# A change to a kernel

A Trainium2 kernel in Tile for eight cores. Each change is traced through the code before it is run; then its result is given, and at the end why.

## The inputs

From the reference program:

~~~python
kernel_name = 'mk_conv_attn_hybrid_d2_conv_nchw256_r2_1ec99b'
~~~

The reference program's inputs, by name, type and shape, before any split over the cores:

~~~text
x: bfloat16 [32, 128, 32, 32]
L0_conv_Wq: bfloat16 [128, 128]
L0_conv_bq: bfloat16 [128]
L0_conv_Wk: bfloat16 [128, 128]
L0_conv_bk: bfloat16 [128]
L0_conv_Wv: bfloat16 [128, 128]
L0_conv_bv: bfloat16 [128]
L1_attn_in_proj_w: bfloat16 [2, 512, 128]
L1_attn_conv_w: bfloat16 [2, 256, 4]
L1_attn_conv_b: bfloat16 [2, 256]
L1_attn_x_proj_w: bfloat16 [2, 48, 256]
L1_attn_dt_proj_w: bfloat16 [2, 256, 16]
L1_attn_dt_proj_b: bfloat16 [2, 256]
L1_attn_A_log: bfloat16 [2, 256, 16]
L1_attn_Dp: bfloat16 [2, 256]
L1_attn_out_proj_w: bfloat16 [2, 128, 256]
L1_attn_ln_g: bfloat16 [128]
L1_attn_ln_b: bfloat16 [128]
L1_attn_w1: bfloat16 [256, 128]
L1_attn_b1: bfloat16 [256]
L1_attn_w2: bfloat16 [128, 256]
L1_attn_b2: bfloat16 [128]
L1_ffn_attention_mask: bfloat16 [8, 1, 1, 2048]
L1_ffn_wr: bfloat16 [128, 1]
L1_ffn_br: bfloat16 [1]
L1_ffn_w1: bfloat16 [128, 512]
L1_ffn_b1: bfloat16 [512]
L1_ffn_w2: bfloat16 [512, 128]
L1_ffn_b2: bfloat16 [128]
~~~

## The kernel

This version passes the check below.

~~~python
import numpy as np
import concourse.bass as bass
from concourse import mybir
from concourse.kernels.custom_comms.mesh import tile_mesh_allgather_device
F32 = mybir.dt.float32
BF = mybir.dt.bfloat16
ALU = mybir.AluOpType
AF = mybir.ActivationFunctionType
AX = mybir.AxisListType
GROUPS = [list(range(8))]
NB = 4
L = 1024
DS = 16
KK = 511
NDG = 2
RING = 6
def input_shard_spec():
    return {"x": (("core_a", "core_b", "hbm"), None, None, None)}
def kernel(tc, ins, outs):
    nc = tc.nc
    V, S, G, SY = nc.vector, nc.scalar, nc.gpsimd, nc.sync
    PSUM = bass.MemoryType.PSUM
    out = outs[0]
    import contextlib
    with contextlib.ExitStack() as es:
        cp = es.enter_context(tc.tile_pool(name="const", bufs=1))
        bp = es.enter_context(tc.tile_pool(name="batch", bufs=2))
        wp = es.enter_context(tc.tile_pool(name="work", bufs=1))
        po = es.enter_context(tc.tile_pool(name="po", bufs=2, space=PSUM))
        early = tc.tile_pool(name="early", bufs=1, space=PSUM)
        pe_ = early.__enter__()
        cur = {"pool": pe_, "tag": "w", "bufs": 2}
        def use(pool, tag, bufs):
            cur.update(pool=pool, tag=tag, bufs=bufs)
        def o_f():
            return cur["pool"].tile([128, 512], F32, name="o", tag=cur["tag"], bufs=cur["bufs"])
        def o_b():
            return cur["pool"].tile([128, 8, 128], BF, name="ob", tag=cur["tag"], bufs=cur["bufs"])
        BASE = "natural_log_exp_and_others"
        S.preload_act_table_set(BASE)
        act = S.activation
        cols = {"n": 0.0}
        raw_matmul, raw_transpose = nc.tensor.matmul, nc.tensor.transpose
        class PEng:
            def matmul(self, out, lhsT, rhs, **k):
                cols["n"] += out.free_size() * lhsT.shape[0] / 128.0
                return raw_matmul(out, lhsT=lhsT, rhs=rhs, **k)
            def transpose(self, out, a, b):
                cols["n"] += out.shape[-1]
                return raw_transpose(out, a, b)
        T = PEng()
        def cpy(dst, src):
            return act(dst, src, AF.Copy)
        def load_x(b):
            xb = wp.tile([128, L], BF, name="xb")
            SY.dma_start(out=xb[:], in_=ins["x"][b].rearrange("c h w -> c (h w)"))
            return xb
        xb0 = load_x(0)
        rr = {"n": 0}
        def dma(out, in_):
            rr["n"] += 1
            (SY if rr["n"] % 2 else S).dma_start(out=out, in_=in_)
        eye = np.eye(128, dtype=np.float32)
        tab = nc.inline_tensor(
            np.concatenate([eye, eye - 1.0 / 128.0, np.full((128, 128), 1.0 / 128.0, np.float32), np.ones((128, 128), np.float32)], axis=1),
            name="tab_mats",
        )
        mats = cp.tile([128, 4, 128], BF, name="mats")
        G.dma_start(out=mats[:].rearrange("p a b -> p (a b)"), in_=tab[:, :])
        zeros = cp.tile([128, 128], BF, name="zeros")
        V.memset(zeros[:], 0.0)
        zero = zeros[:]
        ident, cent, avg, ones = (mats[:, i, :] for i in range(4))
        def col(name, ap, k, eng=None):
            raw = cp.tile([128, k], BF, name=name + "_r")
            dma(raw[:], ap)
            t = cp.tile([128, k], F32, name=name)
            V.tensor_copy(t[:], raw[:])
            return t
        def colv(name, vec, k):
            return col(name, vec.rearrange("(k p) -> p k", p=128), k)
        def nat(name, ap, shape, tag=None):
            t = wp.tile(shape, BF, name=name, tag=tag) if tag else cp.tile(shape, BF, name=name)
            dma(t[:], ap)
            return t
        def transposed(dst, srcs, eng=None):
            i = 0
            while i < len(srcs):
                n = min(8, len(srcs) - i)
                o = o_b()
                for k in range(n):
                    rows = srcs[i + k].shape[0]
                    cols = srcs[i + k].shape[1]
                    T.transpose(o[:cols, k, :rows], srcs[i + k], ident[:rows, :rows])
                cpy(dst[:, i:i + n, :], o[:dst.shape[0], :n, :dst.shape[2]])
                i += n
        cdd = [nc.dram_tensor(f"cdd{i}", [16, 1024], BF) for i in range(4)]
        gin = [nc.dram_tensor(f"gin{i}", [128, 1024], BF) for i in range(NB)]
        gout = [nc.dram_tensor(f"gout{i}", [8, 128, 1024], BF) for i in range(NB)]
        wqkv_n = wp.tile([128, 3, 128], BF, name="wqkv_n", tag="hs", bufs=4)
        for i, k in enumerate(("Wq", "Wk", "Wv")):
            dma(wqkv_n[:, i, :], ins["L0_conv_" + k][:, :])
        wqkv = cp.tile([128, 3, 128], BF, name="wqkv")
        transposed(wqkv, [wqkv_n[:, i, :] for i in range(3)])
        bq = colv("bq", ins["L0_conv_bq"][:], 1)
        bk = colv("bk", ins["L0_conv_bk"][:], 1)
        bv = colv("bv", ins["L0_conv_bv"][:], 1)
        bqs = cp.tile([128, 1], F32, name="bqs")
        SC = float(128 ** -0.5)
        V.tensor_scalar(bqs[:], bq[:], SC, None, op0=ALU.mult)
        eps = cp.tile([128, 1], F32, name="eps")
        V.memset(eps[:], 1e-5)
        W = {}
        def w(name, shape, dt=BF):
            W[name] = cp.tile(shape, dt, name=name)
            return W[name]
        def scaled(dst, r):
            for t in range(2):
                for k in range(4):
                    G.tensor_scalar(dst[:, t * 4 + k, :], inp_n[:, r * 4 + t, :], convw[:, r * 2 + t, k:k + 1], None, op0=ALU.mult)
        inp_n = nat("inp_n", ins["L1_attn_in_proj_w"][:, :, :].rearrange("r (k p) c -> p (r k) c", p=128), [128, 8, 128], tag="x2f")
        cwr = cp.tile([128, 4, 4], BF, name="cwr")
        for r in range(2):
            dma(out=cwr[:, 2 * r:2 * r + 2, :], in_=ins["L1_attn_conv_w"][r].rearrange("(k p) c -> p k c", p=128))
        xp_n = nat("xp_n", ins["L1_attn_x_proj_w"][:, :, :].rearrange("r e d -> e r d"), [48, 2, 256], tag="yg1")
        dt_n = wp.tile([128, 4, 16], BF, name="dt_n", tag="yg2")
        alog = cp.tile([128, 4, 16], BF, name="alog")
        for r in range(2):
            dma(out=dt_n[:, 2 * r:2 * r + 2, :], in_=ins["L1_attn_dt_proj_w"][r].rearrange("(k p) c -> p k c", p=128))
            dma(out=alog[:, 2 * r:2 * r + 2, :], in_=ins["L1_attn_A_log"][r].rearrange("(k p) c -> p k c", p=128))
        centf = cp.tile([128, 128], F32, name="centf")
        dma(out=centf[:], in_=tab[:, 128:256])
        convb = col("convb", ins["L1_attn_conv_b"][:, :].rearrange("r (k p) -> p (r k)", p=128), 4)
        dtb = col("dtb", ins["L1_attn_dt_proj_b"][:, :].rearrange("r (k p) -> p (r k)", p=128), 4)
        convw = cp.tile([128, 4, 4], F32, name="convw")
        V.tensor_copy(convw[:], cwr[:])
        cws0 = wp.tile([128, 8, 128], BF, name="cws0", tag="E")
        scaled(cws0, 0)
        cw = cp.tile([128, 16, 128], BF, name="cw")
        zw = cp.tile([128, 4, 128], BF, name="zw")
        xpw = cp.tile([128, 4, 48], BF, name="xpw")
        dtw = cp.tile([16, 4, 128], BF, name="dtw")
        aneg = cp.tile([128, 4, 16], F32, name="aneg")
        dgd = [nc.dram_tensor(f"dgd{i}", [128, 8, 1024], BF) for i in range(NDG)]
        ddp = cp.tile([128, 4, 128], BF, name="ddp")
        mask = cp.tile([128, 64], BF, name="mask")
        V.tensor_tensor(mask[:], mats[:, 0, 0:64], mats[:, 0, 64:128], op=ALU.add)
        def prep_a():
            yield
            transposed(xpw, [xp_n[:, r, t * 128:(t + 1) * 128] for r in range(2) for t in range(2)])
            act(aneg[:], alog[:], AF.Exp)
            V.tensor_scalar(aneg[:], aneg[:], -1.0, None, op0=ALU.mult)
            yield
            transposed(dtw, [dt_n[:, i, :] for i in range(4)])
            yield
            transposed(cw[:, 0:8, :], [cws0[:, i, :] for i in range(8)])
            yield
        def prep_b():
            zt = wp.tile([128, 1024], BF, name="zt", tag="t1")
            V.memset(zt[:], 0.0)
            for i in range(NDG):
                SY.dma_start(out=dgd[i][:, :, :], in_=zt[:].unsqueeze(1).to_broadcast([128, 8, 1024]))
            dpc = col("dpc", ins["L1_attn_Dp"][:, :].rearrange("r (k p) -> p (r k)", p=128), 4)
            for i in range(4):
                G.tensor_scalar(ddp[:, i, :], ident, dpc[:, i:i + 1], None, op0=ALU.mult)
            cws1 = wp.tile([128, 8, 128], BF, name="cws1", tag="E")
            scaled(cws1, 1)
            W["cws1"] = cws1
            transposed(zw, [inp_n[:, r * 4 + 2 + t, :] for r in range(2) for t in range(2)])
            yield
        def prep_c():
            transposed(cw[:, 8:16, :], [W["cws1"][:, i, :] for i in range(8)])
            yield
        def prep_d():
            identf = w("identf", [128, 128], F32)
            dma(out=identf[:], in_=tab[:, 0:128])
            brr = cp.tile([128, 1], BF, name="brr")
            dma(out=brr[:], in_=ins["L1_ffn_br"][:].partition_broadcast(128))
            nt = np.zeros((128, 1024 + 896), np.float32)
            for p in range(128):
                nt[p, : 896 + p] = -1e-30
            ntab = nc.inline_tensor(nt, name="tab_tri")
            G.dma_start(out=w("negtri", [128, 1920])[:], in_=ntab[:, :])
            op_n = nat("op_n", ins["L1_attn_out_proj_w"][:, :, :].rearrange("r c d -> c r d"), [128, 2, 256], tag="yg2")
            w1_n = nat("w1_n", ins["L1_attn_w1"][:, :].rearrange("(k p) c -> p k c", p=128), [128, 2, 128], tag="yg3")
            w2_n = nat("w2_n", ins["L1_attn_w2"][:, :], [128, 256], tag="x2")
            lnb_r = cp.tile([128, 1], BF, name="lnb_r")
            dma(out=lnb_r[:], in_=ins["L1_attn_ln_b"][:].rearrange("(k p) -> p k", p=128))
            W["f1"] = nat("f1", ins["L1_ffn_w1"][:, :], [128, 512])
            W["f2"] = nat("f2", ins["L1_ffn_w2"][:, :].rearrange("(k p) c -> p k c", p=128), [128, 4, 128])
            wr = nat("wr", ins["L1_ffn_wr"][:, :], [128, 1])
            yield 2
            V.tensor_copy(w("br", [128, 1], F32)[:], brr[:])
            lng = colv("lng", ins["L1_attn_ln_g"][:], 1)
            b1 = colv("b1", ins["L1_attn_b1"][:], 2)
            b2 = colv("b2", ins["L1_attn_b2"][:], 1)
            W["fb1"] = colv("fb1", ins["L1_ffn_b1"][:], 4)
            W["fb2"] = colv("fb2", ins["L1_ffn_b2"][:], 1)
            wrf = w("wrf", [128, 1], F32)
            V.tensor_copy(wrf[:], wr[:])
            V.tensor_scalar(w("wrb", [128, 128], F32)[:], ones, wrf[:, 0:1], None, op0=ALU.mult)
            transposed(w("ow", [128, 4, 128]), [op_n[:, r, t * 128:(t + 1) * 128] for r in range(2) for t in range(2)])
            yield
            w1t = cp.tile([128, 2, 128], BF, name="w1t")
            transposed(w1t, [w1_n[:, i, :] for i in range(2)])
            w2t = cp.tile([128, 2, 128], BF, name="w2t")
            transposed(w2t, [w2_n[:, i * 128:(i + 1) * 128] for i in range(2)])
            yield
            b1f = w("b1f", [128, 2], F32)
            o = o_f()
            for k in range(2):
                T.matmul(o[:, k:k + 1], lhsT=w1t[:, k, :], rhs=lnb_r[:], start=True, stop=True)
            V.tensor_tensor(b1f[:], o[:, 0:2], b1[:], op=ALU.add)
            V.tensor_scalar(w("w1g", [128, 2, 128])[:], w1t[:], lng[:, 0:1], None, op0=ALU.mult)
            o = o_f()
            for k in range(2):
                T.matmul(o[:, :128], lhsT=w1_n[:, k, :], rhs=w2t[:, k, :], start=(k == 0), stop=(k == 1))
            V.tensor_scalar(w("wlin", [128, 128])[:], o[:, :128], lng[:, 0:1], 0.01, op0=ALU.mult, op1=ALU.mult)
            b1h = cp.tile([128, 2], BF, name="b1h")
            V.tensor_copy(b1h[:], b1f[:])
            yield
            o = o_f()
            for k in range(2):
                T.matmul(o[:, 0:1], lhsT=w2t[:, k, :], rhs=b1h[:, k:k + 1], start=(k == 0), stop=(k == 1))
            V.scalar_tensor_tensor(w("b2f", [128, 1], F32)[:], o[:, 0:1], 0.01, b2[:], op0=ALU.mult, op1=ALU.add)
            V.tensor_scalar(w("w2s", [128, 2, 128])[:], w2t[:], 0.99, None, op0=ALU.mult)
            yield
        H = [slice(0, 512), slice(512, 1024)]
        st, fill, later = {}, [], []
        def layernorm(src, emit):
            for h in range(2):
                c = o_f()
                T.matmul(c[:], lhsT=centf[:] if src.dtype == F32 else cent, rhs=src[:, H[h]], start=True, stop=True)
                sq = wp.tile([128, 512], BF, name="sq")
                act(sq[:], c[:], AF.Square)
                yield
                v = o_f()
                T.matmul(v[:], lhsT=avg, rhs=sq[:], start=True, stop=True)
                lv = wp.tile([128, 512], F32, name="lv")
                act(lv[:], v[:], AF.Ln, bias=eps[:, 0:1])
                rs = wp.tile([128, 512], F32, name="rstd")
                act(rs[:], lv[:], AF.Exp, scale=-0.5)
                yield
                emit(h, c, rs)
            yield
        def attn(b):
            d = st[b] = {k: {} for k in ("xc", "sz", "dt", "uT", "dg", "yg")}
            xb = xb0 if b == 0 else load_x(b)
            yield
            q = wp.tile([128, L], BF, name="q", tag="s0")
            k = wp.tile([128, L], BF, name="k", tag="s1")
            for i, (dst, bias, sc) in enumerate(((q, bqs, SC), (k, bk, 1.0))):
                for h in range(2):
                    o = o_f()
                    T.matmul(o[:], lhsT=wqkv[:, i, :], rhs=xb[:, H[h]], start=True, stop=True)
                    act(dst[:, H[h]], o[:], AF.Identity, bias=bias[:, 0:1], scale=sc)
                yield
            vT = wp.tile([128, 8, 128], BF, name="vT", tag="s2")
            for h in range(2):
                o = o_f()
                for j in range(4):
                    m = h * 4 + j
                    T.matmul(o[:, j * 128:(j + 1) * 128], lhsT=xb[:, m * 128:(m + 1) * 128], rhs=wqkv[:, 2, :], start=True, stop=True)
                cpy(vT[:, h * 4:h * 4 + 4, :], o[:].rearrange("p (a c) -> p a c", a=4))
            yield
            t0 = bp.tile([128, L], F32, name="t0")
            d["t0"] = t0
            ET = {}
            def finish(nh):
                ob = o_f()
                for m in range(8):
                    T.matmul(ob[:], lhsT=ones, rhs=ET[nh][:, m, :], start=(m == 0), stop=(m == 7))
                rb = wp.tile([128, 512], F32, name="rb", tag="rstd")
                act(rb[:], ob[:], AF.Ln)
                act(rb[:], rb[:], AF.Exp, scale=-1.0)
                yield
                oa = o_f()
                for m in range(8):
                    T.matmul(oa[:], lhsT=vT[:, m, :], rhs=ET[nh][:, m, :], start=(m == 0), stop=(m == 7))
                yield
                av = wp.tile([128, 512], F32, name="av", tag="lv")
                V.tensor_tensor(av[:], oa[:], rb[:], op=ALU.mult)
                V.scalar_tensor_tensor(t0[:, H[nh]], av[:], bv[:, 0:1], xb[:, H[nh]], op0=ALU.add, op1=ALU.add)
            nd = wp.tile([128, 8, 128], BF, name="nd")
            def maxima(nb):
                mx2 = wp.tile([128, 2], F32, name="mx2", bufs=2)
                for h in range(2):
                    o = o_f()
                    T.matmul(o[:], lhsT=q[:, nb * 128:(nb + 1) * 128], rhs=k[:, H[h]], start=True, stop=True)
                    V.reduce_max(mx2[:, h:h + 1], o[:], axis=AX.X)
                nm = wp.tile([128, 1], F32, name="nm", bufs=2)
                V.tensor_reduce(nm[:], mx2[:], op=ALU.max, axis=AX.X, negate=True)
                V.tensor_scalar(nd[:, nb, :], ident, nm[:, 0:1], None, op0=ALU.mult)
            for nb in range(4):
                maxima(nb)
                yield
            for nh in range(2):
                ET[nh] = wp.tile([128, 8, 512], BF, name="ET", tag="et")
                for m in range(8):
                    o = o_f()
                    T.matmul(o[:], lhsT=k[:, m * 128:(m + 1) * 128], rhs=q[:, H[nh]], start=True, stop=False)
                    T.matmul(o[:], lhsT=ones, rhs=nd[:, nh * 4:nh * 4 + 4, :].rearrange("p a c -> p (a c)"), start=False, stop=True)
                    act(ET[nh][:, m, :], o[:], AF.Exp)
                    if m % 2:
                        if nh == 0:
                            maxima(4 + m // 2)
                        yield
                yield from finish(nh)
            yield
        def pre0(b):
            d = st[b]
            xp = d["xp"] = [wp.tile([128, L + 4], BF, name=f"xp{r}", tag=f"s{r}") for r in range(2)]
            for r in range(2):
                V.memset(xp[r][:, 0:4], 0.0)
            def emit(h, c, rs):
                V.tensor_tensor(xp[0][:, 4 + h * 512:4 + (h + 1) * 512], c[:], rs[:], op=ALU.mult)
            yield from layernorm(d["t0"], emit)
            G.tensor_copy(xp[1][:, 4:4 + L], xp[0][:, 4 + L - 1:3:-1])
            yield from direction(b, 0)
        def gate(b, r):
            xp = st[b]["xp"][r]
            for t in range(2):
                for h in range(2):
                    o = o_f()
                    T.matmul(o[:], lhsT=zw[:, r * 2 + t, :], rhs=xp[:, 4 + h * 512:4 + (h + 1) * 512], start=True, stop=True)
                    act(st[b]["sz"][2 * r + t][:, H[h]], o[:], AF.Silu)
            S.preload_act_table_set(BASE)
            yield
        def direction(b, r):
            d = st[b]
            xp = d["xp"][r]
            pa = bp.tile([128, 4, L], BF, name="pa", bufs=2)
            for t in range(2):
                i = r * 2 + t
                d["xc"][i], d["sz"][i] = pa[:, t, :], pa[:, 2 + t, :]
                for h in range(2):
                    o = o_f()
                    for k in range(4):
                        s0 = 1 + k + h * 512
                        T.matmul(o[:], lhsT=cw[:, i * 4 + k, :], rhs=xp[:, s0:s0 + 512], start=(k == 0), stop=(k == 3))
                    act(pa[:, t, H[h]], o[:], AF.Silu, bias=convb[:, i:i + 1])
                yield "hold"
            first = b == 0 and r == 0
            if not first:
                yield from gate(b, r)
            ev = V.tensor_copy if first else cpy
            xd = wp.tile([48, L], BF, name="xd")
            for h in range(2):
                o = o_f()
                for t in range(2):
                    T.matmul(o[:48, :], lhsT=xpw[:, r * 2 + t, :], rhs=pa[:, t, H[h]], start=(t == 0), stop=(t == 1))
                ev(xd[:, H[h]], o[:48, :])
            cd = cdd[(b * 2 + r) % 4]
            SY.dma_start(out=cd[:, :], in_=xd[32:48, :])
            yield
            o = o_f()
            for j in range(8):
                for hh in range(2):
                    for t in range(2):
                        c0 = hh * 512 + j * 64
                        T.matmul(o[hh * 64:hh * 64 + 64, j * 16:(j + 1) * 16], lhsT=pa[:, t, c0:c0 + 64], rhs=xpw[:, r * 2 + t, 16:32], start=(t == 0), stop=(t == 1))
            bt = wp.tile([128, 8, 16], BF, name="bt", bufs=2)
            ev(bt[:], o[:, :128].rearrange("p (j s) -> p j s", j=8))
            dg = bp.tile([128, 8, 64, 16], BF, name="dg")
            d["dg"][r] = dg
            if first:
                yield
                for c in range(4):
                    (V if c < 2 else G).tensor_tensor(
                        dg[:, :, :, 4 * c:4 * c + 4],
                        bt[:, :, 4 * c:4 * c + 4].unsqueeze(2).to_broadcast([128, 8, 64, 4]),
                        mask[:].unsqueeze(1).unsqueeze(3).to_broadcast([128, 8, 64, 4]),
                        op=ALU.mult,
                    )
            else:
                dd = dgd[(b * 2 + r) % NDG]
                for hh in range(2):
                    base = dd[hh * 64:hh * 64 + 64, :, 0:16]
                    diag = bass.AP(tensor=base.tensor, offset=base.offset, ap=[[8192 + 16, 64], [1024, 8], [1, 16]])
                    SY.dma_start(out=diag, in_=bt[hh * 64:hh * 64 + 64, :, :])
                yield
                SY.dma_start(out=dg[:].rearrange("p j q s -> p (j q s)"), in_=dd[:, :, :].rearrange("p j f -> p (j f)"))
            dt = bp.tile([128, 2, L], BF, name="dt", bufs=2)
            for t in range(2):
                i = r * 2 + t
                d["dt"][i] = dt[:, t, :]
                for h in range(2):
                    o = o_f()
                    T.matmul(o[:], lhsT=dtw[:, i, :], rhs=xd[:16, H[h]], start=True, stop=True)
                    act(dt[:, t, H[h]], o[:], AF.Softplus, bias=dtb[:, i:i + 1])
            S.preload_act_table_set(BASE)
            yield 2
            uu = []
            for t in range(2):
                u = wp.tile([128, L], BF, name="u", tag="s5" if t == 0 else "s2")
                uu.append(u)
                V.tensor_tensor(
                    u[:].rearrange("p (j h q) -> p h j q", h=2, j=8),
                    dt[:, t, :].rearrange("p (h j q) -> p h j q", h=2, j=8),
                    pa[:, t, :].rearrange("p (h j q) -> p h j q", h=2, j=8),
                    op=ALU.mult,
                )
            yield
            for t in range(2):
                o = o_b()
                for j in range(8):
                    T.transpose(o[:, j, :], uu[t][:, j * 128:(j + 1) * 128], ident)
                uT = bp.tile([128, 8, 128], BF, name="uT", bufs=4)
                cpy(uT[:], o[:])
                d["uT"][2 * r + t] = uT
                yield
        U = [(b, i, s) for b in range(NB) for i in range(4) for s in range(DS)]
        TOT = len(U)
        cbs, at, bt_, hs_, hc_, yt = {}, {}, {}, {}, {}, {}
        def load_c(n):
            b, i, s = U[n]
            cbs[n // 4] = wp.tile([128, 4, L], BF, name="cb", bufs=2)
            SY.dma_start(out=cbs[n // 4][:], in_=cdd[(b * 2 + i // 2) % 4][s:s + 4, :].partition_broadcast(128))
        def decay(n):
            b, i, s = U[n]
            at[n] = wp.tile([128, L], F32, name="a", bufs=6)
            act(at[n][:], st[b]["dt"][i], AF.Exp, scale=aneg[:, i, s:s + 1])
        def inject(n):
            b, i, s = U[n]
            dg, uT = st[b]["dg"][i // 2], st[b]["uT"][i]
            bt_[n] = pb.tile([128, L], F32, name="bps")
            for j in range(8):
                for h in range(2):
                    c0 = h * 512 + j * 64
                    T.matmul(bt_[n][:, c0:c0 + 64], lhsT=uT[h * 64:h * 64 + 64, j, :], rhs=dg[h * 64:h * 64 + 64, j, :, s], start=True, stop=True)
        def scan(n):
            hs_[n] = wp.tile([128, L], BF, name="hs", bufs=4)
            V.tensor_tensor_scan(hs_[n][:], at.pop(n)[:], bt_.pop(n)[:], 0.0, ALU.mult, ALU.add)
        def weigh(n):
            hc_[n] = wp.tile([128, L], BF, name="hc", bufs=4)
            (V if n == TOT - 1 else G).tensor_tensor(hc_[n][:], hs_.pop(n)[:], cbs[n // 4][:, n % 4, :], op=ALU.mult)
        def collect(n):
            b, i, s = U[n]
            d = st[b]
            if s == 0:
                yt[0] = py.tile([128, L], F32, name="y")
                for h in range(2):
                    T.matmul(yt[0][:, H[h]], lhsT=ddp[:, i, :], rhs=d["xc"][i][:, H[h]], start=True, stop=False)
            hc = hc_.pop(n)
            for h in range(2):
                T.matmul(yt[0][:, H[h]], lhsT=ident, rhs=hc[:, H[h]], start=False, stop=(s == DS - 1))
            if s == DS - 1:
                yg = wp.tile([128, L], BF, name=f"yg{i}")
                V.tensor_tensor(yg[:], yt[0][:], d["sz"][i], op=ALU.mult)
                d["yg"][i] = yg
        def keep_warm(want):
            while cols["n"] < want:
                T.matmul(yt[0][:, 0:512], lhsT=zero, rhs=mats[:].rearrange("p a b -> p (a b)"), start=False, stop=False)
        def post_m(b):
            d = st[b]
            m = wp.tile([128, L], BF, name="m", tag="m")
            d["m"] = m
            for h in range(2):
                o = o_f()
                for i in range(4):
                    T.matmul(o[:], lhsT=W["ow"][:, i, :], rhs=d["yg"][i][:, H[h]], start=(i == 0), stop=(i == 3))
                cpy(m[:, H[h]], o[:])
            yield
        def post(b):
            d = st[b]
            m = d["m"]
            hn = wp.tile([128, L], BF, name="hn", tag="s0")
            def emit(h, c, rs):
                V.tensor_tensor(hn[:, H[h]], c[:], rs[:], op=ALU.mult)
            yield from layernorm(m, emit)
            hid = [wp.tile([128, L], BF, name=f"hid{k}", tag=("s2", "s5")[k]) for k in range(2)]
            for k in range(2):
                for h in range(2):
                    o = o_f()
                    T.matmul(o[:], lhsT=W["w1g"][:, k, :], rhs=hn[:, H[h]], start=True, stop=True)
                    act(hid[k][:, H[h]], o[:], AF.Relu, bias=W["b1f"][:, k:k + 1])
                yield
            t1 = wp.tile([128, L], F32, name="t1")
            for h in range(2):
                o = o_f()
                T.matmul(o[:], lhsT=W["identf"][:], rhs=d["t0"][:, H[h]], start=True, stop=False)
                T.matmul(o[:], lhsT=ident, rhs=m[:, H[h]], start=False, stop=False)
                T.matmul(o[:], lhsT=W["wlin"][:], rhs=hn[:, H[h]], start=False, stop=False)
                for k in range(2):
                    T.matmul(o[:], lhsT=W["w2s"][:, k, :], rhs=hid[k][:, H[h]], start=False, stop=(k == 1))
                act(t1[:, H[h]], o[:], AF.Identity, bias=W["b2f"][:, 0:1])
                yield
            x2 = wp.tile([128, L], BF, name="x2")
            x2f = wp.tile([128, L], F32, name="x2f")
            def emit2(h, c, rs):
                V.tensor_tensor(x2f[:, H[h]], c[:], rs[:], op=ALU.mult)
                G.tensor_copy(x2[:, H[h]], x2f[:, H[h]])
            yield from layernorm(t1, emit2)
            o = o_f()
            for j in range(8):
                T.matmul(o[:, j:j + 1], lhsT=x2f[:, j * 128:(j + 1) * 128], rhs=W["wrf"][:], start=True, stop=True)
            wi = wp.tile([128, 8], F32, name="wi")
            cpy(wi[:], o[:, :8])
            yield
            wb = wp.tile([128, L], F32, name="wb", tag="wb")
            for h in range(2):
                o = o_f()
                T.matmul(o[:], lhsT=W["wrb"][:], rhs=x2f[:, H[h]], start=True, stop=True)
                cpy(wb[:, H[h]], o[:])
            yield
            rank = wp.tile([128, 8], F32, name="rank")
            junk = wp.tile([128, L], BF, name="junk", tag="E")
            def count(j):
                V.scalar_tensor_tensor(junk[:], wb[:], wi[:, j:j + 1], W["negtri"][:, 896 - 128 * j:896 - 128 * j + L], op0=ALU.subtract, op1=ALU.is_gt, accum_out=rank[:, j:j + 1])
            for j in range(8):
                fill.append(lambda j=j: count(j))
            base = wp.tile([128, L], BF, name="base", tag="s3")
            G.tensor_tensor(base[:], t1[:], x2f[:], op=ALU.add)
            d["sel"] = (wi, rank, base, x2)
            yield
        def postB(b):
            while fill:
                fill.pop(0)()
            wi, rank, base, x2 = st[b]["sel"]
            fh = wp.tile([128, 4, L], BF, name="fh", tag="et")
            for k in range(4):
                for h in range(2):
                    o = o_f()
                    T.matmul(o[:], lhsT=W["f1"][:, k * 128:(k + 1) * 128], rhs=x2[:, H[h]], start=True, stop=True)
                    act(fh[:, k, H[h]], o[:], AF.Gelu_apprx_tanh, bias=W["fb1"][:, k:k + 1])
                if k == 1:
                    yield "hold"
            S.preload_act_table_set(BASE)
            sel = wp.tile([128, 8], F32, name="sel")
            V.tensor_scalar(sel[:], rank[:], KK - 0.5, None, op0=ALU.is_lt)
            sw = wp.tile([128, 8], F32, name="sw")
            V.scalar_tensor_tensor(sw[:], wi[:], W["br"][:, 0:1], sel[:], op0=ALU.add, op1=ALU.mult)
            swd = wp.tile([128, 8, 128], BF, name="swd", tag="s5")
            for j in range(8):
                V.tensor_scalar(swd[:, j, :], ident, sw[:, j:j + 1], None, op0=ALU.mult)
            yield 1
            swb = wp.tile([128, L], BF, name="swb", tag="E")
            for h in range(2):
                o = o_f()
                T.matmul(o[:], lhsT=ones, rhs=swd[:, h * 4:h * 4 + 4, :].rearrange("p a c -> p (a c)"), start=True, stop=True)
                cpy(swb[:, H[h]], o[:])
            yield
            res = wp.tile([128, L], BF, name="res", tag="m")
            of = []
            for h in range(2):
                o = o_f()
                of.append(o)
                for k in range(4):
                    T.matmul(o[:], lhsT=W["f2"][:, k, :], rhs=fh[:, k, H[h]], start=(k == 0), stop=(k == 3))
                yield
            for h in range(2):
                yw = wp.tile([128, 512], BF, name="yw", bufs=2)
                V.scalar_tensor_tensor(yw[:], of[h][:], W["fb2"][:, 0:1], swb[:, H[h]], op0=ALU.add, op1=ALU.mult)
                V.tensor_tensor(res[:, H[h]], yw[:], base[:, H[h]], op=ALU.add)
            SY.dma_start(out=gin[b][:, :], in_=res[:])
            yield
            tile_mesh_allgather_device(tc, gout[b][:, :, :], gin[b][:, :], replica_groups=GROUPS)
            def store():
                for r in range(8):
                    SY.dma_start(out=out[r * NB + b].rearrange("c h w -> c (h w)"), in_=gout[b][r])
            later.append(store)
            yield
        def tail():
            b = NB - 1
            d = st[b]
            dummy = pb.tile([128, L], F32, name="bps")
            def warm(k):
                for _ in range(k):
                    T.matmul(dummy[:, 0:512], lhsT=zero, rhs=mats[:].rearrange("p a b -> p (a b)"), start=True, stop=True)
            def pair(n=[0]):
                n[0] += 1
                if n[0] % 2:
                    p = pb.tile([128, L], F32, name="bps")
                    return [p[:, H[0]], p[:, H[1]]]
                return [po.tile([128, 512], F32, name="o", tag="o", bufs=2)[:] for _ in range(2)]
            def scratch(dt=BF, n=1):
                return [wp.tile([128, 512], dt, name="hs", bufs=4) for _ in range(2)]
            def norm(src, emit):
                c = pair()
                sq, lv, rs = scratch(), scratch(F32), None
                for h in range(2):
                    T.matmul(c[h], lhsT=centf[:] if src.dtype == F32 else cent, rhs=src[:, H[h]], start=True, stop=True)
                    if h == 0:
                        act(sq[h][:], c[h], AF.Square)
                    else:
                        cb16 = wp.tile([128, 512], BF, name="sq")
                        V.tensor_copy(cb16[:], c[h])
                        V.tensor_tensor(sq[h][:], cb16[:], cb16[:], op=ALU.mult)
                warm(2)
                v = pair()
                rs = scratch(F32)
                for h in range(2):
                    T.matmul(v[h], lhsT=avg, rhs=sq[h][:], start=True, stop=True)
                    act(lv[h][:], v[h], AF.Ln, bias=eps[:, 0:1])
                    act(rs[h][:], lv[h][:], AF.Exp, scale=-0.5)
                warm(4)
                for h in range(2):
                    emit(h, c[h], rs[h])
            om = pair()
            for h in range(2):
                for i in range(3):
                    T.matmul(om[h], lhsT=W["ow"][:, i, :], rhs=d["yg"][i][:, H[h]], start=(i == 0), stop=False)
            y = yt[0]
            hc = hc_.pop(TOT - 1)
            yg = wp.tile([128, L], BF, name="yg3")
            for h in range(2):
                T.matmul(y[:, H[h]], lhsT=ident, rhs=hc[:, H[h]], start=False, stop=True)
                V.tensor_tensor(yg[:, H[h]], y[:, H[h]], d["sz"][3][:, H[h]], op=ALU.mult)
            warm(2)
            m = wp.tile([128, L], BF, name="m", tag="m")
            for h in range(2):
                T.matmul(om[h], lhsT=W["ow"][:, 3, :], rhs=yg[:, H[h]], start=False, stop=True)
                (cpy if h == 0 else V.tensor_copy)(m[:, H[h]], om[h])
            acc = py.tile([128, L], F32, name="y")
            t0 = d["t0"]
            T.matmul(acc[:, H[0]], lhsT=W["identf"][:], rhs=t0[:, H[0]], start=True, stop=False)
            hn = wp.tile([128, L], BF, name="hn", tag="s0")
            def emit(h, c, rs):
                V.tensor_tensor(hn[:, H[h]], c, rs[:], op=ALU.mult)
            norm(m, emit)
            T.matmul(acc[:, H[1]], lhsT=W["identf"][:], rhs=t0[:, H[1]], start=True, stop=False)
            for h in range(2):
                T.matmul(acc[:, H[h]], lhsT=ident, rhs=m[:, H[h]], start=False, stop=False)
            hid = [wp.tile([128, L], BF, name=f"hid{k}", tag=("s2", "s5")[k]) for k in range(2)]
            hp = [pair(), pair()]
            for h in range(2):
                for k in range(2):
                    T.matmul(hp[k][h], lhsT=W["w1g"][:, k, :], rhs=hn[:, H[h]], start=True, stop=True)
                    if k == 0:
                        act(hid[k][:, H[h]], hp[k][h], AF.Relu, bias=W["b1f"][:, k:k + 1])
                    else:
                        V.tensor_scalar(hid[k][:, H[h]], hp[k][h], W["b1f"][:, k:k + 1], 0.0, op0=ALU.add, op1=ALU.max)
                T.matmul(acc[:, H[h]], lhsT=W["wlin"][:], rhs=hn[:, H[h]], start=False, stop=False)
            t1 = wp.tile([128, L], F32, name="t1")
            for h in range(2):
                for k in range(2):
                    T.matmul(acc[:, H[h]], lhsT=W["w2s"][:, k, :], rhs=hid[k][:, H[h]], start=False, stop=(k == 1))
                if h == 0:
                    act(t1[:, H[h]], acc[:, H[h]], AF.Identity, bias=W["b2f"][:, 0:1])
                else:
                    V.tensor_scalar(t1[:, H[h]], acc[:, H[h]], W["b2f"][:, 0:1], None, op0=ALU.add)
            warm(2)
            x2 = wp.tile([128, L], BF, name="x2")
            x2f = wp.tile([128, L], F32, name="x2f")
            def emit2(h, c, rs):
                V.tensor_tensor(x2f[:, H[h]], c, rs[:], op=ALU.mult)
                G.tensor_copy(x2[:, H[h]], x2f[:, H[h]])
            norm(t1, emit2)
            wb = py.tile([128, L], F32, name="y")
            (wp_, _) = pair()
            for h in range(2):
                T.matmul(wb[:, H[h]], lhsT=W["wrb"][:], rhs=x2f[:, H[h]], start=True, stop=True)
                for j in range(4 * h, 4 * h + 4):
                    T.matmul(wp_[:, j:j + 1], lhsT=x2f[:, j * 128:(j + 1) * 128], rhs=W["wrf"][:], start=True, stop=True)
            wi = wp.tile([128, 8], F32, name="wi")
            V.tensor_copy(wi[:], wp_[:, :8])
            base = wp.tile([128, L], BF, name="base", tag="s3")
            G.tensor_tensor(base[:], t1[:], x2f[:], op=ALU.add)
            rank = wp.tile([128, 8], F32, name="rank")
            junk = wp.tile([128, L], BF, name="junk", tag="E")
            for j in range(8):
                V.scalar_tensor_tensor(junk[:], wb[:], wi[:, j:j + 1], W["negtri"][:, 896 - 128 * j:896 - 128 * j + L], op0=ALU.subtract, op1=ALU.is_gt, accum_out=rank[:, j:j + 1])
            fh = wp.tile([128, 4, L], BF, name="fh", tag="et")
            for k in range(4):
                f = pair()
                for h in range(2):
                    T.matmul(f[h], lhsT=W["f1"][:, k * 128:(k + 1) * 128], rhs=x2[:, H[h]], start=True, stop=True)
                    act(fh[:, k, H[h]], f[h], AF.Gelu_apprx_tanh, bias=W["fb1"][:, k:k + 1])
            ff = pair()
            for h in range(2):
                for k in range(4):
                    T.matmul(ff[h], lhsT=W["f2"][:, k, :], rhs=fh[:, k, H[h]], start=(k == 0), stop=(k == 3))
            yb = wp.tile([128, L], BF, name="yb", tag="s0")
            for h in range(2):
                act(yb[:, H[h]], ff[h], AF.Identity, bias=W["fb2"][:, 0:1])
            warm(12)
            sel = wp.tile([128, 8], F32, name="sel")
            V.tensor_scalar(sel[:], rank[:], KK - 0.5, None, op0=ALU.is_lt)
            sw = wp.tile([128, 8], F32, name="sw")
            V.scalar_tensor_tensor(sw[:], wi[:], W["br"][:, 0:1], sel[:], op0=ALU.add, op1=ALU.mult)
            swd = wp.tile([128, 8, 128], BF, name="swd", tag="s5")
            for j in (0, 4, 1, 5, 2, 6, 3, 7):
                if j < 4:
                    V.tensor_scalar(swd[:, j, :], ident, sw[:, j:j + 1], None, op0=ALU.mult)
                else:
                    act(swd[:, j, :], ident, AF.Copy, scale=sw[:, j:j + 1])
            sp = pair()
            res = wp.tile([128, L], BF, name="res", tag="m")
            for h in range(2):
                T.matmul(sp[h], lhsT=ones, rhs=swd[:, h * 4:h * 4 + 4, :].rearrange("p a c -> p (a c)"), start=True, stop=True)
            every = [bp.tile([128, 8, 512], BF, name="dg") for _ in range(2)]
            for h in range(2):
                yw = wp.tile([128, 512], BF, name="yw", bufs=2)
                V.tensor_tensor(yw[:], sp[h], yb[:, H[h]], op=ALU.mult)
                V.tensor_tensor(res[:, H[h]], yw[:], base[:, H[h]], op=ALU.add)
                tile_mesh_allgather_device(tc, every[h][:], res[:, H[h]], "R p f -> S p R f", replica_groups=GROUPS)
            for h in range(2):
                for r in range(8):
                    (SY, S)[r % 2].dma_start(out=out[r * NB + b].rearrange("c h w -> c (h w)")[:, H[h]], in_=every[h][:, r, :])
        def step(g, *where):
            if where:
                use(*where)
            v = next(g, "end")
            rest["n"] = v if isinstance(v, int) else 0
            rest["hold"] = v == "hold"
            return v != "end"
        rest = {"n": 0}
        EO, EW = (pe_, "eo", 4), (pe_, "w", 2)
        ALL = {mybir.EngineType.PE, mybir.EngineType.DVE, mybir.EngineType.Activation, mybir.EngineType.Pool}
        with tc.manual_schedule(engines=ALL):
            prep, a0 = prep_a(), attn(0)
            n = 0
            while step(a0, *EO):
                n += 1
                if n > 2:
                    step(prep, *EW)
            while step(prep, *EW):
                pass
            p0 = pre0(0)
            while step(p0, *EO):
                pass
        early.__exit__(None, None, None)
        pb = es.enter_context(tc.tile_pool(name="pb", bufs=2, space=PSUM, reuse_waits="tile"))
        py = es.enter_context(tc.tile_pool(name="py", bufs=1, space=PSUM, reuse_waits="tile"))
        use(po, "o", 2)
        def side(b):
            j = []
            if b > 0:
                j.append((64 * b + 3, post_m(b - 1)))
                j.append((0, post(b - 1)))
            if b == 0:
                j += [(0, prep_b()), (0, gate(0, 0)), (0, prep_c())]
            j.append((0, direction(b, 1)))
            if b == 0:
                j.append((0, prep_d()))
            if b > 0:
                j.append((0, postB(b - 1)))
            if b + 1 < NB:
                j.append((0, attn(b + 1)))
                j.append((0, pre0(b + 1)))
            return j
        RATES = [1.15, 1.25, 1.25, 1.1]
        AHEAD, LATE = 5, 3
        def advance(jobs):
            if not step(jobs[0][1]):
                jobs.pop(0)
        with contextlib.ExitStack() as ms:
            ms.enter_context(tc.manual_schedule(engines=ALL))
            load_c(0)
            made = AHEAD
            for n in range(AHEAD):
                decay(n)
            inject(0)
            jobs = []
            for b in range(NB):
                jobs += side(b)
                credit, hold, late_n = 0.0, 0, None
                for n in range(64 * b, 64 * b + 64):
                    cols["n"] = 0.0
                    if n % 64 == 32 - AHEAD - 1:
                        while jobs and jobs[0][1].__name__ not in ("prep_d", "postB", "attn", "pre0"):
                            advance(jobs)
                    if n % 64 == 64 - AHEAD - 1 and b + 1 < NB:
                        while jobs and True:
                            advance(jobs)
                    while made <= n:
                        decay(made)
                        made += 1
                    if n + 1 < TOT:
                        inject(n + 1)
                    scan(n)
                    weigh(n)
                    if n % 4 == 0 and n + 4 < TOT:
                        load_c(n + 4)
                    if n >= LATE:
                        collect(n - LATE)
                    credit = min(credit + RATES[b], 3.0)
                    while jobs and credit >= 1.0 and n >= max(jobs[0][0], hold):
                        credit -= 1.0
                        advance(jobs)
                        hold = n + rest["n"]
                    if fill and n % 64 > 3:
                        fill.pop(0)()
                    if later:
                        late_n = late_n or n + 10
                        if n == late_n:
                            later.pop()()
                            late_n = None
                    if not rest["hold"]:
                        for _ in range(2):
                            if made < min(n + AHEAD, TOT - 1) + 1:
                                decay(made)
                                made += 1
                    if n >= LATE and U[n - LATE][2] < DS - 1:
                        keep_warm(2500)
            while jobs:
                if not step(jobs[0][1]):
                    jobs.pop(0)
            while later:
                later.pop()()
            for n in range(TOT - LATE, TOT - 1):
                collect(n)
            tail()
~~~

## The check

Each version is built for the chip and then run in the instruction-level simulator with its race detector on. The run must end, and the outputs must be finite and agree with the reference within bounds. A version can fail by a data race, a semaphore race, a deadlock, NaN or inf, wrong values, a read of memory that it has not written, or a refusal by the build. The simulator fills memory that was never written with NaN and refuses most reads of bytes that still belong to an earlier tile. Tile gives a tile its slot at its first write; tiles of one tag take their slots in the order in which the code first writes them, while other ready work may be reordered; a deadlock over slots is found when the kernel is built.

## Change 1, to the kernel above

~~~diff
--- before.py
+++ after.py
@@ -18,7 +18,7 @@
     return {"x": (("core_a", "core_b", "hbm"), None, None, None)}
 def kernel(tc, ins, outs):
     nc = tc.nc
-    V, S, G, SY = nc.vector, nc.scalar, nc.gpsimd, nc.sync
+    S, G, SY = nc.scalar, nc.gpsimd, nc.sync
     PSUM = bass.MemoryType.PSUM
     out = outs[0]
     import contextlib
@@ -38,12 +38,29 @@
             return cur["pool"].tile([128, 8, 128], BF, name="ob", tag=cur["tag"], bufs=cur["bufs"])
         BASE = "natural_log_exp_and_others"
         S.preload_act_table_set(BASE)
-        act = S.activation
+        debt = {"act": 0.0, "dve": 0.0, "pe": 0.0}
+        def act(out, in_, func, **k):
+            debt["act"] += out.free_size() / 1200.0 + 0.15
+            return S.activation(out, in_, func, **k)
+        def base_set():
+            debt["act"] += 2.5
+            S.preload_act_table_set(BASE)
+        class DVE:
+            def __getattr__(self, name):
+                f = getattr(nc.vector, name)
+                def call(out, in_, *a, **k):
+                    n = max(out.free_size(), in_.free_size()) if hasattr(in_, "free_size") else out.free_size()
+                    slow = name == "reduce_max" or any(hasattr(x, "dtype") and x.dtype == F32 for x in (out, in_))
+                    debt["dve"] += n / (960.0 if slow else 1920.0) + 0.07
+                    return f(out, in_, *a, **k)
+                return call
+        V = DVE()
         cols = {"n": 0.0}
         raw_matmul, raw_transpose = nc.tensor.matmul, nc.tensor.transpose
         class PEng:
             def matmul(self, out, lhsT, rhs, **k):
                 cols["n"] += out.free_size() * lhsT.shape[0] / 128.0
+                debt["pe"] += out.free_size() * lhsT.shape[0] / 128.0 / 2000.0 * (4 if lhsT.dtype == F32 else 1) + 0.01
                 return raw_matmul(out, lhsT=lhsT, rhs=rhs, **k)
             def transpose(self, out, a, b):
                 cols["n"] += out.shape[-1]
@@ -189,6 +206,9 @@
             W["f1"] = nat("f1", ins["L1_ffn_w1"][:, :], [128, 512])
             W["f2"] = nat("f2", ins["L1_ffn_w2"][:, :].rearrange("(k p) c -> p k c", p=128), [128, 4, 128])
             wr = nat("wr", ins["L1_ffn_wr"][:, :], [128, 1])
+            limit = w("limit", [128, 8], F32)
+            for j in range(8):
+                V.memset(limit[:, j:j + 1], KK - 0.5 - 128.0 * j)
             yield 2
             V.tensor_copy(w("br", [128, 1], F32)[:], brr[:])
             lng = colv("lng", ins["L1_attn_ln_g"][:], 1)
@@ -324,7 +344,7 @@
                     o = o_f()
                     T.matmul(o[:], lhsT=zw[:, r * 2 + t, :], rhs=xp[:, 4 + h * 512:4 + (h + 1) * 512], start=True, stop=True)
                     act(st[b]["sz"][2 * r + t][:, H[h]], o[:], AF.Silu)
-            S.preload_act_table_set(BASE)
+            base_set()
             yield
         def direction(b, r):
             d = st[b]
@@ -388,7 +408,7 @@
                     o = o_f()
                     T.matmul(o[:], lhsT=dtw[:, i, :], rhs=xd[:16, H[h]], start=True, stop=True)
                     act(dt[:, t, H[h]], o[:], AF.Softplus, bias=dtb[:, i:i + 1])
-            S.preload_act_table_set(BASE)
+            base_set()
             yield 2
             uu = []
             for t in range(2):
@@ -504,19 +524,35 @@
                 cpy(wb[:, H[h]], o[:])
             yield
             rank = wp.tile([128, 8], F32, name="rank")
-            junk = wp.tile([128, L], BF, name="junk", tag="E")
-            def count(j):
-                V.scalar_tensor_tensor(junk[:], wb[:], wi[:, j:j + 1], W["negtri"][:, 896 - 128 * j:896 - 128 * j + L], op0=ALU.subtract, op1=ALU.is_gt, accum_out=rank[:, j:j + 1])
-            for j in range(8):
-                fill.append(lambda j=j: count(j))
+            beat = wp.tile([128, 29 * 128], BF, name="beat", tag="et")
+            for j in range(7, -1, -1):
+                fill.append(lambda j=j: count(j, beat, wb, wi, rank))
             base = wp.tile([128, L], BF, name="base", tag="s3")
             G.tensor_tensor(base[:], t1[:], x2f[:], op=ALU.add)
-            d["sel"] = (wi, rank, base, x2)
-            yield
+            d["sel"] = (wi, rank, base, x2, beat)
+            yield
+        def pos(j):
+            return 128 * sum(7 - i for i in range(j))
+        def count(j, beat, wb, wi, rank):
+            n = 128 * (8 - j)
+            V.scalar_tensor_tensor(beat[:, pos(j):pos(j) + n], wb[:, 128 * j:], wi[:, j:j + 1], W["negtri"][:, 896:896 + n], op0=ALU.subtract, op1=ALU.is_gt, accum_out=rank[:, j:j + 1])
+        def ranked(beat, rank, o):
+            T.matmul(o[:, 0:1], lhsT=zero, rhs=ones[:, 0:1], start=True, stop=True)
+            for i in range(1, 8):
+                for j in range(i):
+                    c0 = pos(j) + 128 * (i - j)
+                    T.matmul(o[:, i:i + 1], lhsT=beat[:, c0:c0 + 128], rhs=ones[:, 0:1], start=(j == 0), stop=(j == i - 1))
+            lead = wp.tile([128, 8], F32, name="lead")
+            V.tensor_tensor(lead[:], rank[:], o[:, 0:8], op=ALU.subtract)
+            sel = wp.tile([128, 8], F32, name="sel")
+            V.tensor_tensor(sel[:], lead[:], W["limit"][:], op=ALU.is_lt)
+            return sel
         def postB(b):
             while fill:
                 fill.pop(0)()
-            wi, rank, base, x2 = st[b]["sel"]
+            wi, rank, base, x2, beat = st[b]["sel"]
+            sel = ranked(beat, rank, o_f()[:])
+            yield
             fh = wp.tile([128, 4, L], BF, name="fh", tag="et")
             for k in range(4):
                 for h in range(2):
@@ -525,9 +561,7 @@
                     act(fh[:, k, H[h]], o[:], AF.Gelu_apprx_tanh, bias=W["fb1"][:, k:k + 1])
                 if k == 1:
                     yield "hold"
-            S.preload_act_table_set(BASE)
-            sel = wp.tile([128, 8], F32, name="sel")
-            V.tensor_scalar(sel[:], rank[:], KK - 0.5, None, op0=ALU.is_lt)
+            base_set()
             sw = wp.tile([128, 8], F32, name="sw")
             V.scalar_tensor_tensor(sw[:], wi[:], W["br"][:, 0:1], sel[:], op0=ALU.add, op1=ALU.mult)
             swd = wp.tile([128, 8, 128], BF, name="swd", tag="s5")
@@ -657,9 +691,9 @@
             base = wp.tile([128, L], BF, name="base", tag="s3")
             G.tensor_tensor(base[:], t1[:], x2f[:], op=ALU.add)
             rank = wp.tile([128, 8], F32, name="rank")
-            junk = wp.tile([128, L], BF, name="junk", tag="E")
-            for j in range(8):
-                V.scalar_tensor_tensor(junk[:], wb[:], wi[:, j:j + 1], W["negtri"][:, 896 - 128 * j:896 - 128 * j + L], op0=ALU.subtract, op1=ALU.is_gt, accum_out=rank[:, j:j + 1])
+            beat = bp.tile([128, 29 * 128], BF, name="beat", tag="dg")
+            for j in range(7, -1, -1):
+                count(j, beat, wb, wi, rank)
             fh = wp.tile([128, 4, L], BF, name="fh", tag="et")
             for k in range(4):
                 f = pair()
@@ -673,9 +707,8 @@
             yb = wp.tile([128, L], BF, name="yb", tag="s0")
             for h in range(2):
                 act(yb[:, H[h]], ff[h], AF.Identity, bias=W["fb2"][:, 0:1])
-            warm(12)
-            sel = wp.tile([128, 8], F32, name="sel")
-            V.tensor_scalar(sel[:], rank[:], KK - 0.5, None, op0=ALU.is_lt)
+            warm(8)
+            sel = ranked(beat, rank, pair()[0])
             sw = wp.tile([128, 8], F32, name="sw")
             V.scalar_tensor_tensor(sw[:], wi[:], W["br"][:, 0:1], sel[:], op0=ALU.add, op1=ALU.mult)
             swd = wp.tile([128, 8, 128], BF, name="swd", tag="s5")
@@ -739,8 +772,7 @@
                 j.append((0, attn(b + 1)))
                 j.append((0, pre0(b + 1)))
             return j
-        RATES = [1.15, 1.25, 1.25, 1.1]
-        AHEAD, LATE = 5, 3
+        AHEAD, LATE, SLACK = 5, 3, 0.3
         def advance(jobs):
             if not step(jobs[0][1]):
                 jobs.pop(0)
@@ -754,9 +786,12 @@
             jobs = []
             for b in range(NB):
                 jobs += side(b)
-                credit, hold, late_n = 0.0, 0, None
+                hold, late_n = 0, None
                 for n in range(64 * b, 64 * b + 64):
                     cols["n"] = 0.0
+                    for k in ("act", "pe"):
+                        debt[k] = min(max(debt[k] - 2.18 - debt["dve"], -1.0), 4.0)
+                    debt["dve"] = 0.0
                     if n % 64 == 32 - AHEAD - 1:
                         while jobs and jobs[0][1].__name__ not in ("prep_d", "postB", "attn", "pre0"):
                             advance(jobs)
@@ -769,14 +804,15 @@
                     if n + 1 < TOT:
                         inject(n + 1)
                     scan(n)
+                    debt["dve"] = 0.0
                     weigh(n)
                     if n % 4 == 0 and n + 4 < TOT:
                         load_c(n + 4)
                     if n >= LATE:
                         collect(n - LATE)
-                    credit = min(credit + RATES[b], 3.0)
-                    while jobs and credit >= 1.0 and n >= max(jobs[0][0], hold):
-                        credit -= 1.0
+                    k = 0
+                    while jobs and k < 2 and max(debt["act"], debt["pe"]) < SLACK and n >= max(jobs[0][0], hold):
+                        k += 1
                         advance(jobs)
                         hold = n + rest["n"]
                     if fill and n % 64 > 3:
~~~

### Trace

**Step 1. The hunks in order.**
- `V` becomes a `DVE` proxy, `act` a wrapper, and `base_set` and `debt` are new; matmul adds to `debt["pe"]`. All of this is host bookkeeping.
- `limit`: const tile [128,8] F32, eight memsets in `prep_d`.
- `gate` and `direction` call `base_set()`.
- `post`: `junk` (tag "E") goes; `beat` [128,3712] BF takes tag "et"; counts run j = 7..0.
- New functions `pos`, `count`, `ranked` (one PSUM bank, 29 matmuls, tiles `lead` and `sel`).
- `postB`: `ranked` plus a `yield` ahead of `fh`; the old `sel` goes.
- `tail`: `beat` on bp tag "dg" (2 bufs); `warm(8)`; `ranked(..., pair()[0])`.
- Main loop: credit is replaced by debt, at most two jobs per trip.

**Step 2. Does any call break the proxy's `call(out, in_, *a, **k)`?** The V calls pass their first two operands by position: `V.memset(zeros[:], 0.0)`, `V.reduce_max(mx2[:, h:h + 1], o[:], axis=AX.X)`, the scan. A float `in_` is caught by both `hasattr` tests. Every `act` call passes `out, in_, func` by position too. The `k` reused in the main loop is not a free variable of any nested function.

**Step 3. Do the `beat` rows overlap?** `pos` advances by 7-i blocks while `count(j)` writes 8-j blocks. pos(0)=0 writes [0,1024); pos(1)=896 writes [896,1792); pos(7)=3584 writes [3584,3712). So row j's last block lands on row j+1's diagonal block. The order is 7 down to 0 (`fill` is popped from the front), so row j is written last and survives. `ranked` reads `c0 = pos(j) + 128 * (i - j)` with i>j, never a diagonal block: j=0,i=7 is 896; j=1,i=2 is 1024; j=6,i=7 is 3456+128=3584, written after count(7). All 3712 columns are written, and Tile orders the WAW and RAW pairs.

**Step 4. Is the rank the same number?** The old count for element 128i+p covers all m. The new `rank[i]` covers m ≥ 128i. An earlier block j holds 128 elements, of which those not beaten by (i,p) beat it. The matmul with lhsT=`beat` block and rhs of ones sums over q the cases where (i,p) beats (j,q). Total = rank + 128i - o, so `lead < 510.5 - 128i` is the old test; `limit` holds 510.5, 382.5, ..., -385.5. For ties, negtri column 896+128 or more is 0, so a later element needs a strict win and the earlier one takes the tie, as before. The diagonal slice is `896:896+n`, at most 1920, the table width. Rounding between `wb` and `wi` already entered the old comparison.

**Step 5. Written bits in `ranked`.** Column 0 gets 0 from `zero`. Column i opens with `start=(j == 0)` and closes before i+1 opens. The Trainium skill's PSUM page says a first matmul clears the bank's bits but not its data, so finished columns keep their sums. No other group is open in that bank. `lead` takes one PSUM and one SBUF input, which is legal on the vector engine; `beat` is BF against BF `ones`.

**Step 6. Slots of "et" (one buffer, 8192 B; `beat` 7424 B).** First writes run ET, ET (attn), beat at count(7), fh, then the next ET. `postB` flushes `fill`, then `ranked` reads, then `fh` is written. The readers of each tile are emitted before the next tile's first write, so no cycle forms.

**Step 7. `tail` slots.** Pairs: om 1, c 2, v 3, hp 4 and 5, c 6, v 7, `wp_` 8, f 9..12, ff 13, ranked 14 (po), sp now 15 (pb). Pair 14 leaves its second tile unwritten, which takes no slot. sp takes a pb slot after ff is read by the `yb` acts, and `dummy` is last written in `warm(8)`, earlier. "dg": beat, every[0], every[1] on two slots; beat's last reader, `ranked`, is emitted before the gathers, so every[1] can get its slot.

**Step 8. Space, in bytes per partition.** const: 22016 with `limit`. batch: 8192+16384+32768+8192+8192 = 73728. work: 116576 with `lead`. Sum 212320 against about 212,800; about 500 remain. The change itself adds 64, and "E" stays 2048 for `swb`.

**Step 9. Can the new pacing put a job too early?** The danger is `direction(b+1,0)`, whose `pa` takes the slot of (b,0), still read as `sz` by collect(64b+31) at trip 64b+34. If PE fills both po tiles and needs a third before that collect, it stalls for ever.

For b≥1: post_m 2, post 18, direction 10, postB 9, attn 22, layernorm 5 make 66 calls, from offset 3 at two per trip, so the first conv is no earlier than offset 36. That is past 34.

For b=0: prep_b 2, gate 2, prep_c 2, direction 10, prep_d 6, attn 22, layernorm 5 make 49 calls; two per trip alone would allow about trip 24. The debt has to be traced.

**Step 10. The debt for b=0.** The prelude leaves act and pe clipped to 4.0. A decay costs 1.00 against 2.18, so act at the starts of trips 1..4 is 2.82, 1.64, 0.46, -0.72: first job at trip 4. gate costs 4×0.577+2.5 = 4.8 at trip 5, blocking until trip 8 (0.26). direction's convs cost 2.13 of pe each; its gate follows near trip 14 and drives act to the 4.0 clip, with catch-up decays holding it until about trip 21. xd and softplus follow near 21-22, and the forced drain at trip 26 ends direction. prep_d, attn and layernorm need 33 more calls, at least 16 trips, so the conv comes around trip 40 or later. Deadline 34 is met with room.

**Step 11. Late side and needed-by points.** The drain at offset 26 finishes direction(b,1) before decay(64b+32), which is emitted at offset 27 at the earliest, and before load_c at 28. The drain at 58 precedes load_c at 60. `while made <= n` supplies each scan although `rest["hold"]` may persist; at most six `a` tiles live, bufs=6. Leftover jobs of b=3 run after the loop, ahead of `tail`.

**Step 12. Weighing.** No fault follows from the printed lines. The riskiest access is `beat`'s overlapping rows, closed by `for j in range(7, -1, -1)`. Next is the pacing at b=0, closed by the 4.8 table costs and the cap `k < 2`. The forecast is a pass, with residual doubt about slot order under the new pacing.

Verdict before the run: it passes the check (chance of passing: 85 in 100).

### Result

The version read memory that it had not written, or went out of bounds.

~~~text
concourse.bass_interp.WorkerFailure: Worker process crashed during simulation: 1 (exit code 1), 2 (exit code 1), 3 (exit code 1), 4 (exit code 1), 5 (exit code 1), 6 (exit code 1), 7 (exit code 1), 8 (exit code 1)
Worker 1 raised RuntimeError: Attempt to read data for sbuf tensor ddp_181 (id: 36) accessed memory that's uninitialized
(The other workers' errors are in this exception's `raised`, and on stderr.)
~~~

## Trying a fix

The message names `ddp`. Its only writer is `G.tensor_scalar(ddp[:, i, :], ...)` in the first call of `prep_b`; its reader is the `lhsT=ddp[:, i, :]` matmul of `collect` at `s == 0`, reached at trip 3 through `collect(n - LATE)`. The old credit of 1.15 ran `prep_b` at trip 0. Under the new test `max(debt["act"], debt["pe"]) < SLACK`, the prelude leaves act at 4.0, then 2.82, 1.64 and 0.46 at trips 1 to 3, all above 0.3. The writer comes a trip late; jobs also stand after `collect` in a trip. Step 10 found trip 4 but checked only for jobs that come too early. A repair must emit the first call of `prep_b` before trip 3, whatever the debt. Trip 0 restores its former place and keeps the debt pacing.

~~~diff
--- before.py
+++ after.py
@@ -811,4 +811,6 @@
                     if n >= LATE:
                         collect(n - LATE)
+                    if n == 0:
+                        advance(jobs)
                     k = 0
                     while jobs and k < 2 and max(debt["act"], debt["pe"]) < SLACK and n >= max(jobs[0][0], hold):
~~~

The first call of `prep_b` writes all four `ddp` slices at trip 0, before `collect(0)`. Its copy and memset leave act near 0.37 at trip 3, so `gate(0, 0)` comes at trip 4, ahead of the `sz` read at trip 18. No tile or byte is added, and the first conv of batch 1 still comes after trip 34. Doubt remains over later pacing and the `dg` slots in `tail`, which the first fault hid. Chance of passing: 83 in 100.

The patched version passed the check.

The run confirms that `ddp` is written before it is read, and that no second fault was hidden; the patched version was not run on a chip. The patch cures the fault and exempts one call from the debt test. The try's "must emit the first call of `prep_b` before trip 3" is too strict: trip 3 above `collect(0)` would also do. `advance(jobs)` after `jobs += side(b)`, for `b == 0`, is another place.

## Why change 1 failed

Tile derives dependencies from accesses in the order in which they are traced. A matmul traced ahead of the only write to its operand has no write to wait for, and a write traced later cannot supply it. Before the change, only the pacing kept that order. A chip (not run) would be harmed: stale SBUF bytes would enter `y` for block 0.

The trace in hindsight. Step 10 computed the deciding trip, and its act values recount correctly to rounding, but it used them only to show that no job comes too early. Step 11 is headed "needed-by points" and checks the decays, `load_c`, the scans and the leftover jobs, but not what the first `collect` reads. Setting step 10's trip 4 beside `LATE` = 3 shows the failure.

Step 12's "No fault follows from the printed lines" is thus false, and its closing of the pacing at b=0 covers only the early side. The job counts 66 and 49 in step 9, the layout in step 3 and the pair numbering in step 7 recount correctly, and the patched version leaves those parts as they were.

To carry over. When a change alters when queued setup work may start, find each tile that work writes first, and compare the first trip on which a job can run with the first trip that reads the tile, including reads placed above the job loop in the same trip.
